# A change to a kernel

A Trainium2 kernel in raw Bass. Each change is traced through the code before it is run; then its result is given, and at the end why.

## The inputs

From the reference program:

~~~python
kernel_name = 'mk_sandwich_d2_jaxref_r8_0720e9'
~~~

The reference program's inputs, by name, type and shape:

~~~text
L0_attn_h: float32 [2, 512, 256]
L0_attn_wq: float32 [2048, 256]
L0_attn_bq: float32 [2048]
L0_attn_wk: float32 [2048, 256]
L0_attn_bk: float32 [2048]
L0_attn_wv: float32 [2048, 256]
L0_attn_bv: float32 [2048]
L0_attn_wo: float32 [256, 2048]
L0_attn_bo: float32 [256]
L0_attn_ln_g: float32 [256]
L0_attn_ln_b: float32 [256]
L0_ffn_gate_W_packed: int32 [2048, 128]
L0_ffn_gate_scales: float32 [2048, 8]
L0_ffn_up_W_packed: int32 [2048, 128]
L0_ffn_up_scales: float32 [2048, 8]
L0_ffn_down_W_packed: int32 [256, 1024]
L0_ffn_down_scales: float32 [256, 64]
L1_attn_W_qkv: float32 [768, 256]
L1_attn_W_out: float32 [256, 256]
L1_ffn_lut: float32 [16]
L1_ffn_gate_idx: int32 [688, 256]
L1_ffn_up_idx: int32 [688, 256]
L1_ffn_down_idx: int32 [256, 688]
~~~

## The kernel

This version passes the check below. Parts that the changes do not touch are left out, as marked.

~~~python
from contextlib import ExitStack
import concourse.bass as bass
from concourse import mybir
ALU = mybir.AluOpType
ACT = mybir.ActivationFunctionType
AX_X = mybir.AxisListType.X
F32 = mybir.dt.float32
F16 = mybir.dt.float16
BF16 = mybir.dt.bfloat16
FP8 = mybir.dt.float8e4
I32 = mybir.dt.int32
U16 = mybir.dt.uint16
U8 = mybir.dt.uint8
P = 128
B, S, D = 2, 512, 256
TPB = S // P
KC = D // P
HEADS, DK = 16, 128
# ... lines 19 to 21 left out
X_SCALE = 16.0
W_SCALE = 256.0
# ... lines 24 to 41 left out
NIBBLES = 2
# ... lines 43 to 56 left out
FFN_SCALE = 1 / W_SCALE
ATT1_SCALE = OUT1_SCALE / (ATT_SCALE * W_SCALE)
INTER = 688
I_TILES = -(-INTER // P)
LUT = 16
# ... lines 62 to 64 left out
DOWN_COLS = I_TILES * D
HALF = P // 2
# ... lines 67 to 74 left out
GATE_PAIRS = -(-GU_COLS // 512)
UNIT = S // 2
A_UNITS = 2 * B
ROWS_OF = ((0, TPB), (TPB, 2 * TPB), (TPB, TPB + 2), (TPB + 2, 2 * TPB))
# ... lines 79 to 85 stand in the diff
          (3, 0, "y"), (3, 2, "y"), (3, 3, "y"))
SHIFTED = tuple(e for e in EVENTS if e[:2] in ((0, 0), (0, 1), (1, 0), (1, 2), (2, 0), (2, 2)))
COPIED = ((0, 0), (0, 1), (3, 0))
SUMS = ((0, 0), (0, 1), (1, 3), (2, 3), (3, 0), (3, 2), (3, 3))
# ... lines 90 to 92 left out
def sandwich(nc, x_in, per_head, bqT, bkT, bvT, bo, gT, bT, ropes, w1T, packed, scales, codes, lut, out):
    with ExitStack() as ctx:
# ... lines 95 to 98 left out
        bank = [ctx.enter_context(nc.psum_tensor(f"bank{i}", [P, 512], F32)) for i in range(8)]
        acc_bank, row_bank, proj_bank, o_bank = bank[0:2], bank[2:6], bank[6], bank[7]
        S_bank, T_bank = row_bank[0:2], row_bank[2:4]
        x = sb("x", [P, B * TPB, D], F32)
        xa = sb("xa", [P, B * TPB, D], F32)
        nrm = sb("nrm", [P, B * TPB, D], F32)
        stats = sb("stats", [P, B * TPB, 6], F32)
        mv = sb("mv", [P, B * TPB, 2], F32)
        mv0 = sb("mv0", [P, B, TPB, 2], F32)
# ... lines 108 to 148 left out
        spread = sb("spread", [P, LUT // 2, P], F16)
# ... lines 150 to 164 left out
        gel = turned[:, 0, 0:2, :]
        inter = turned[:, 0, 2:4, :]
# ... lines 167 to 171 left out
        ih = [qkh[:, i, 0, :] for i in range(2)]
        il = [qkl[:, i, 0, :] for i in range(2)]
        G_bank, U_bank = S_bank, T_bank
        side_bank = bank[6:8]
# ... lines 176 to 182 left out
        spare16 = spare[:, :, :].rearrange("p f s -> p (f s)").bitcast(F16).rearrange("p (e i n) -> p e i n", i=2, n=512)
        r16 = [a[:, :, :].rearrange("p w s -> p (w s)").bitcast(F16).rearrange("p (e i n) -> p e i n", i=2, n=512) for a in (rr, rope)]
        hot = [[spare16[:, e, :, :] for e in range(4)] + [a[:, e, :, :] for a in r16 for e in range(2)],
               [vh, vl, oh, ol, qkh[:, :, 1, :], qkl[:, :, 1, :]] + [hot_more[:, i, :, :] for i in range(2)]]
# ... lines 187 to 192 stand in the diff
        fh = [w.rearrange("p (c n) -> p c n", c=NIBBLES) for w in wh[0:3]]
        fl = [w.rearrange("p (c n) -> p c n", c=NIBBLES) for w in wl[0:3]]
        s_x = [sem("s_x0"), sem("s_x1")]
# ... lines 196 to 218 left out
        a_w2 = sem("a_w2")
# ... lines 220 to 222 left out
        t_up = sem("t_up")
        t_down = sem("t_down")
        a_gelu = sem("a_gelu")
        d_inter = sem("d_inter")
        a_ih = sem("a_ih")
        g_il = sem("g_il")
        t_qkv = sem("t_qkv")
        a_expo = sem("a_expo")
# ... lines 231 to 305 left out
        def q_piece(j):
            c0 = j // 3 * Q_COLS
            return j % 3, slice(c0, c0 + Q_COLS)
        def lookup(s):
            c0, n = CHUNKS[s // 2]
            rows = slice(s % 2 * HALF, (s % 2 + 1) * HALF)
# ... lines 312 to 318 left out
        def row_slice(part):
            return slice(*ROWS_OF[part])
        def y_halves(phase, part):
            passes = [e[:2] for e in SHIFTED if e[2] == "y"]
            return sum(len(rows_of(q)) // 2 for _, q in passes[:passes.index((phase, part))])
        def x_pass(phase, part):
            return [e[:2] for e in SHIFTED if e[2] == "x"].index((phase, part))
# ... lines 326 to 336 stand in the diff
        def out_bank(u):
            return side_bank[(0, 1, 0, 1)[u]]
        def tokens(u):
            return slice(u * UNIT, (u + 1) * UNIT)
# ... lines 341 to 351 stand in the diff
            return n + 1 - (n >= JOINT[0])
        def hidden_columns(n):
            if n not in JOINT:
                return slice(0, S), None
            return (None, slice(0, S)) if n < RUN4 else (slice(0, UNIT), slice(UNIT, S))
# ... lines 357 to 375 left out
        def _(sp):
# ... lines 377 to 424 left out
            sp.wait_ge(d_acc, B)
            sp.wait_ge(g_w32, 2 * NIBBLES)
            for s in range(LOOKUPS):
# ... lines 428 to 430 left out
                for h in range(2):
                    sp.dma_start(idx[h * HALF:(h + 1) * HALF, s % 4, 0:n], codes[rows, c0:c0 + n]).then_inc(s_idx[s % 4], 16)
# ... lines 433 to 438 left out
        def _(pool):
# ... lines 440 to 453 left out
            pool.tensor_tensor(twice[:, :], identf[:, 0:HALF], identf[:, HALF:P], ALU.add).then_inc(g_twice, 1)
            def residual(i):
# ... lines 456 to 460 left out
                pool.tensor_tensor(xa[:, t, :], xa[:, t, :], bo_row[:, :], ALU.add).then_inc(g_res, 1)
            def rotate(u):
# ... lines 463 to 472 left out
                for w, part in enumerate((low, high)[0:1 if u == 0 else 2]):
                    pool.tensor_tensor(rr[low, w, :], cos_a[part], sin_b[part], ALU.subtract)
                    pool.tensor_tensor(rr[high, w, :], cos_b[part], sin_a[part], ALU.add).then_inc(g_rot, 1)
            def low_qk(u):
# ... lines 477 to 480 left out
                for w in range(2):
                    pool.wait_ge(a_qkh, 2 * u + w + 1)
                    pool.tensor_tensor(qkl[:, p, w, :], rr[:, w, :], qkh[:, p, w, :], ALU.subtract).then_inc(g_qkl, 1)
# ... lines 484 to 489 left out
            def scaled(j):
# ... lines 491 to 493 left out
                for c in range(NIBBLES):
                    code = bits_of(j // 2)[:, c, j % 2, :].bitcast(FP8)
                    pool.tensor_tensor(w32[j % 3][:, c, :], code, scl[:, j % 4, :], ALU.mult).then_inc(g_w32, 1)
            def low_inter(n):
                pool.wait_ge(a_ih, n + 1)
# ... lines 499 to 502 left out
                if joint is not None:
                    pool.wait_ge(g_il, n)
                    if own is not None:
                        last.then_inc(g_own, 1)
                        pool.wait_ge(g_own, 1 + (n == JOINT[-1]))
                    last = pool.tensor_tensor(ih[n % 2][high, joint], inter[low, n % 2, joint], ih[n % 2][low, joint], ALU.subtract)
                last.then_inc(g_il, 1)
                if joint is not None:
                    pool.wait_ge(g_il, n + 1)
            def clear_pads(pair):
                pool.wait_ge(a_w2, 2 * pair + 2)
# ... lines 514 to 517 left out
            def weights_of(u):
# ... lines 519 to 522 left out
                if u < 2:
                    pool.wait_ge(d_ksum, u + 1)
                    pool.tensor_tensor(den, rows, k_sum, ALU.mult).then_inc(g_den, 1)
                pool.wait_ge(d_cum, u + 1)
                pool.tensor_tensor(num, rows, kv_sum, ALU.mult).then_inc(g_num, 1)
            def rstd_of(phase, part, what):
                n, rows = event(phase, part, what), row_slice(part)
                scale = 1.0 if what == "x" or (phase, part) in COPIED else ATT1_SCALE if phase == 2 else FFN_SCALE
                pool.wait_ge(d_var, n + 1)
                pool.tensor_scalar(var_eps[:, rows], mv[:, rows, 1], LN_EPS / scale ** 2, None, ALU.add).then_inc(g_var, 1)
                pool.wait_ge(g_var, n + 1)
                pool.tensor_tensor(rstd[:, rows], var_eps[:, rows], minus_half[:, rows], ALU.pow).then_inc(g_rstd, 1)
                pool.wait_ge(g_rstd, n + 1)
            def low_att(u):
# ... lines 537 to 539 left out
                pool.tensor_tensor(attl[u % 2], att, atth[u % 2], ALU.subtract).then_inc(g_attl, 1)
# ... lines 541 to 555 left out
            for m in range(M_TILES):
# ... lines 557 to 559 left out
                if m == 1:
                    rstd_of(1, 0, "x")
# ... lines 562 to 566 left out
                if m == 8:
                    rstd_of(1, 2, "y")
                    low_att(1)
                if m == 9:
                    rstd_of(1, 2, "x")
                if m == 10:
                    rstd_of(2, 0, "y")
                if m == 11:
                    rstd_of(2, 0, "x")
# ... lines 576 to 580 left out
            for m in range(I_TILES):
                if m == 1:
                    low_att(2)
                if m == 2:
                    weights_of(3)
# ... lines 586 to 591 stand in the diff
                if m == 0:
# ... lines 593 to 606 stand in the diff
            for dst, src in ((ln_g, gT), (ln_b, bT), (bias_q, bqT), (bias_k, bkT), (bias_v, bvT)):
                act.dma_start(dst[:, :], src).then_inc(s_ln if dst in (ln_g, ln_b) else s_small, 16)
            act.dma_start(rope[:, :, :], ropes.rearrange("f p s -> p f s")).then_inc(s_rope, 16)
            act.wait_ge(g_const, 7)
# ... lines 611 to 613 left out
            def normal_x0(b, what):
                i = 1 if what == "nrm" else 2 + b
                dst, done = (nrm, a_nrm0) if what == "nrm" else (xa, a_xa)
# ... lines 617 to 620 left out
                last.then_inc(done, 1)
# ... lines 622 to 624 left out
            def sums_of(phase, part):
                if (phase, part) in COPIED:
                    return [nrm[:, t, :] for t in rows_of(part)]
                if phase == 2:
                    return [side_bank[t // 2 % 2][:, t % 2 * D:t % 2 * D + D] for t in rows_of(part)]
# ... lines 630 to 638 left out
            def high_xT0(b, cs=range(KC)):
                for c in cs:
                    act.wait_ge(d_xT, place(b) * KC + c + 1)
                    act.activation(xTh[:, c, b * S:(b + 1) * S], xT[:, c, :], ACT.Copy).then_inc(a_xTh, 1)
            def high_w(j):
                act.wait_ge(s_w[j % 4], 16 * (j // 4 + 1))
                act.activation(w_high(j), stage[:, j % 4, :], ACT.Copy, scale=W_SCALE).then_inc(a_wh, 1)
            def table(func, i):
                act.activation(unread[:, i:i + 1], eps_ln[:, :], func)
# ... lines 648 to 659 left out
            def high_p(u, q):
                b, h, p = head(u)
                if q == 0:
                    act.wait_ge(d_rinv, u + 1)
                    act.activation(rscaled[:, p, :], rinv[:, p, :], ACT.Copy, scale=P_SCALE).then_inc(a_rinv, 1)
# ... lines 665 to 667 left out
                act.activation(row_parts[q][:, :, 0, :], row_bank[q][:, 0:(q + 1) * P].rearrange("p (k n) -> p k n", n=P),
                               ACT.Copy, scale=rscaled[:, p, q:q + 1]).then_inc(a_ph, 1)
            def high_qk(u, w):
# ... lines 671 to 677 left out
                act.activation(qkh[:, p, w, :], rr[:, w, :], ACT.Copy).then_inc(a_qkh, 1)
            def high_v(u):
                b, h, p = head(u)
                act.wait_ge(t_v, u + 1)
                act.activation(vh[:, p, :], o_bank[:, :], ACT.Copy, scale=1 / (X_SCALE * W_SCALE)).then_inc(a_vh, 1)
# ... lines 683 to 716 left out
            def to_bytes(j):
# ... lines 718 to 720 left out
                act.activation(byte[:, j % 4, :], raw[:, j % 4, :], ACT.Copy).then_inc(a_byte, 1)
            def spread_entry(e):
                act.wait_ge(d_lut, 3)
                act.wait_ge(g_twice, 1)
                act.activation(spread[:, e, 0:HALF], twice[:, :], ACT.Copy, scale=lut_own[:, e:e + 1])
                act.activation(spread[:, e, HALF:P], twice[:, :], ACT.Copy, scale=lut_rest[:, e:e + 1]).then_inc(a_lut, 1)
            def high_fp4(j):
                w, cols = q_piece(j)
                act.wait_ge(g_w32, NIBBLES * (j + 1))
                act.activation(fh[w][:, :, cols], w32[j % 3][:, :, :], ACT.Copy, scale=W_SCALE * FP4_AS_FP8).then_inc(a_fh, 1)
            def high_xT(phase, b, cs=range(KC)):
                for c in cs:
                    act.wait_ge(t_xT, TURNS.index((phase, b)) * KC + c + 1)
                    act.activation(xTh[:, c, b * S:(b + 1) * S], turn_bank(phase, b, c)[:, :], ACT.Copy, scale=X_SCALE).then_inc(a_xTh, 1)
            def high_half(phase, u):
                act.wait_ge(t_xT, half_turn(phase, u) + 1)
                act.activation(xTh[:, :, tokens(u)], half_bank(phase, u)[:, :].rearrange("p (c n) -> p c n", n=UNIT),
                               ACT.Copy, scale=X_SCALE).then_inc(a_xTh, 1)
            def to_idx16(pair):
# ... lines 740 to 745 left out
                if pair >= 2:
                    act.wait_ge(d_hot, 2 * (pair - 1))
                act.activation(idx16[pair % 2][:, :, 0:n], idx[:, s:s + 2, 0:n], ACT.Copy).then_inc(a_idx16, 1)
# ... lines 749 to 756 stand in the diff
                    act.wait_ge(d_inter, n - 1)
                act.activation(gel[0:rows, n % 2, :], G_bank[n % 2][0:rows, :], func,
                               scale=1 / (X_SCALE * W_SCALE)).then_inc(a_gelu, 1)
            def gated(n, func, rows=P, between=lambda: None):
                if n:
                    gate_of(n, func, rows)
                between()
                act.wait_ge(d_inter, n + 1)
# ... lines 765 to 774 stand in the diff
                    act.activation(pos[:, w, :], qkv_bank(u, w)[:, :], ACT.Relu, scale=1 / (X_SCALE * W_SCALE))
                    act.activation(expo[:, w, :], qkv_bank(u, w)[:, :], ACT.Exp, scale=1 / (X_SCALE * W_SCALE)).then_inc(a_expo, 1)
            def high_att(u):
# ... lines 778 to 780 left out
                act.activation(atth[u % 2], att, ACT.Copy).then_inc(a_atth, 1)
            act.wait_ge(d_vec, 5)
            for s in STEPS:
                if s == UNITS + 1:
                    gate_of(0, ACT.Gelu_apprx_tanh)
# ... lines 786 to 824 left out
            def between_second(m):
# ... lines 826 to 838 left out
                if m == 12:
                    high_half(2, 2)
            for m in range(M_TILES):
# ... lines 842 to 844 left out
                if m == 3:
                    high_half(2, 0)
                    high_half(2, 1)
                if m == 4:
                    exponents(0)
                if m == 6:
                    exponents(1)
                if m == 11:
                    normal_y(2, 0)
                if m == 12:
                    exponents(2)
                    normal_x(2, 0)
                if m == 13:
                    high_half(3, 0)
# ... lines 859 to 866 stand in the diff
                if m == 4:
                    normal_x(2, 2)
                if m == 5:
                    high_half(3, 2)
            table(ACT.Silu, 2)
            for m in range(I_TILES):
                gated(RUN3 + m, ACT.Silu, i_rows(m), lambda: between_third(m))
# ... lines 874 to 884 stand in the diff
                for h in range(2):
                    dve.memset(entry[h * HALF:(h + 1) * HALF, e:e + 1], float(2 * e + h)).then_inc(d_entry, 1)
            dve.wait_ge(d_entry, LUT)
            def spread_of(phase, part, what, src):
                n = event(phase, part, what)
                for t, rows in zip(rows_of(part), src):
                    last = dve.bn_stats(stats[:, t, :], rows)
                last.then_inc(d_bn, 1)
                gathered(phase, part, what)
# ... lines 894 to 899 left out
            def normalised(part, dst, src):
                for t, to, rows in zip(rows_of(part), dst, src):
                    last = dve.tensor_scalar(to, rows, mv[:, t, 0:1], rstd[:, t:t + 1], ALU.subtract, ALU.mult)
# ... lines 903 to 908 left out
            def shifted(phase, part, what):
                n, rows = event(phase, part, what), row_slice(part)
                dve.wait_ge(g_rstd, n + 1)
                dve.scalar_tensor_tensor(out=shift[:, rows], in0=mv[:, rows, 0], scalar=-1.0, in1=rstd[:, rows],
                                         op0=ALU.mult, op1=ALU.mult).then_inc(d_shift, 1)
# ... lines 914 to 945 left out
            def turned_x0(b, cs=range(KC)):
                for c in cs:
                    dve.wait_ge(t_xT, place(b) * KC + c + 1)
                    dve.tensor_scalar(xT[:, c, :], (proj_bank if b == OTHER else T_bank[c])[:, :], ln_g[:, c:c + 1], ln_b[:, c:c + 1],
                                      ALU.mult, ALU.add).then_inc(d_xT, 1)
            def low_xT0(b, cs=range(KC)):
                for c in cs:
                    dve.wait_ge(a_xTh, place(b) * KC + c + 1)
                    dve.tensor_tensor(xTl[:, c, b * S:(b + 1) * S], xT[:, c, :], xTh[:, c, b * S:(b + 1) * S],
                                      ALU.subtract).then_inc(d_xTl, 1)
# ... lines 956 to 971 left out
            for v in (ln_g, ln_b):
                dve.tensor_scalar(v[:, :], v[:, :], X_SCALE, None, ALU.mult).then_inc(d_vec, 1)
# ... lines 974 to 979 left out
            for v, scale in ((bias_v, P_SCALE), (bias_q, X_SCALE * W_SCALE), (bias_k, X_SCALE * W_SCALE)):
                dve.tensor_scalar(v[:, :], v[:, :], scale, None, ALU.mult).then_inc(d_vec, 1)
# ... lines 982 to 1006 left out
            def rotate(u, w):
# ... lines 1008 to 1015 left out
                dve.scalar_tensor_tensor(out=turned[:, p, 2 * w:2 * w + 2, :], in0=both, scalar=bias, in1=rope[:, :, :],
                                         op0=ALU.add, op1=ALU.mult).then_inc(d_rope, 1)
            def rotated_first():
# ... lines 1019 to 1021 left out
                dve.tensor_tensor(rr[HALF:P, 1, :], cos_b[HALF:P], sin_a[HALF:P], ALU.add).then_inc(d_rot, 1)
# ... lines 1023 to 1026 left out
            def low_p(u, q):
                b, h, p = head(u)
                dve.wait_ge(a_ph, TPB * u + q + 1)
                dve.scalar_tensor_tensor(out=row_parts[q][:, :, 1, :],
                                         in0=row_bank[q][:, 0:(q + 1) * P].rearrange("p (k n) -> p k n", n=P),
                                         scalar=rscaled[:, p, q:q + 1], in1=row_parts[q][:, :, 0, :],
                                         op0=ALU.mult, op1=ALU.subtract).then_inc(d_pl, 1)
            def low_v(u):
                b, h, p = head(u)
                dve.wait_ge(a_vh, u + 1)
                dve.scalar_tensor_tensor(out=vl[:, p, :], in0=o_bank[:, :], scalar=1 / (X_SCALE * W_SCALE), in1=vh[:, p, :],
                                         op0=ALU.mult, op1=ALU.subtract).then_inc(d_vl, 1)
            def low_o(u):
                b, h, p = head(u)
                dve.wait_ge(a_oh, u + 1)
                dve.scalar_tensor_tensor(out=ol[:, p, :], in0=o_bank[:, :], scalar=bias_v[:, h:h + 1], in1=oh[:, p, :],
                                         op0=ALU.add, op1=ALU.subtract).then_inc(d_ol, 1)
            def step(s):
# ... lines 1045 to 1090 left out
                if s in (DONE + 5, DONE + 6):
                    t = 2 * (s - DONE - 5)
                    dve.wait_ge(a_y, t // 2 + 1)
                    dve.tensor_tensor(x[:, t:t + 2, :], x[:, t:t + 2, :], nrm[:, t:t + 2, :], ALU.add).then_inc(d_x0, 1)
# ... lines 1095 to 1100 left out
            def block_out(phase, part):
                if (phase, part) in COPIED:
                    return row_tiles(nrm, part)
                return [row_tile(side_bank if phase == 2 else acc_bank, t) for t in rows_of(part)]
# ... lines 1105 to 1113 left out
            def joined(phase, part):
                rows = row_slice(part)
                dve.tensor_tensor(x[:, rows, :], x[:, rows, :], nrm[:, rows, :], ALU.add).then_inc(d_x, 1)
            def add(phase, part):
                dve.wait_ge(g_rstd, event(phase, part, "y") + 1)
                if (phase, part) in COPIED:
                    normalised(part, row_tiles(nrm, part), row_tiles(nrm, part)).then_inc(d_y, 1)
                    dve.wait_ge(d_y, 1)
                else:
                    normalised(part, row_tiles(nrm, part), block_out(phase, part)).then_inc(d_acc, 1)
                    dve.wait_ge(d_acc, SUMS.index((phase, part)) + 1)
                joined(phase, part)
# ... lines 1126 to 1134 left out
            def attention_sums(b):
                dve.wait_ge(t_op, UNITS if b == FIRST else DONE)
                dve.wait_ge(g_res, B * TPB)
                take_sums(0, b, 1 / (P_SCALE * W_SCALE))
            def low_fp4(j):
                w, cols = q_piece(j)
                dve.wait_ge(a_fh, j + 1)
                dve.scalar_tensor_tensor(out=fl[w][:, :, cols], in0=w32[j % 3][:, :, :], scalar=W_SCALE * FP4_AS_FP8,
                                         in1=fh[w][:, :, cols], op0=ALU.mult, op1=ALU.subtract).then_inc(d_fl, 1)
            def low_xT(phase, b, cs=range(KC)):
                for c in cs:
                    dve.wait_ge(a_xTh, TURNS.index((phase, b)) * KC + c + 1)
                    dve.scalar_tensor_tensor(out=xTl[:, c, b * S:(b + 1) * S], in0=turn_bank(phase, b, c)[:, :], scalar=X_SCALE,
                                             in1=xTh[:, c, b * S:(b + 1) * S],
                                             op0=ALU.mult, op1=ALU.subtract).then_inc(d_xTl, 1)
            def low_half(phase, u):
                dve.wait_ge(a_xTh, half_turn(phase, u) + 1)
                dve.scalar_tensor_tensor(out=xTl[:, :, tokens(u)],
                                         in0=half_bank(phase, u)[:, :].rearrange("p (c n) -> p c n", n=UNIT), scalar=X_SCALE,
                                         in1=xTh[:, :, tokens(u)], op0=ALU.mult, op1=ALU.subtract).then_inc(d_xTl, 1)
            def lut_halves():
# ... lines 1156 to 1164 left out
                dve.tensor_tensor(lut_rest[:, :], lut_own[:, :], lut_h[:, :], ALU.subtract).then_inc(d_lut, 1)
# ... lines 1166 to 1176 left out
            def product_of(n):
                dve.wait_ge(a_gelu, n + 1)
                if n >= 2:
                    dve.wait_ge(g_il, n - 1)
                own, joint = hidden_columns(n)
                if own is not None:
                    dve.wait_ge(t_up, ups(n))
# ... lines 1184 to 1190 left out
                last.then_inc(d_inter, 1)
            def feature(u, w):
                dve.wait_ge(a_expo, 2 * u + w + 1)
                if u >= 2:
                    dve.wait_ge(g_num, u - 1)
                dve.scalar_tensor_tensor(out=phi[u % 2][:, w, :], in0=expo[:, w, :], scalar=1.0, in1=pos[:, w, :],
                                         op0=ALU.min, op1=ALU.add).then_inc(d_phi, 1)
            def weighted(u):
                dve.wait_ge(t_qkv, qkv_done(u, 2))
                dve.wait_ge(d_phi, 2 * u + 1)
                dve.scalar_tensor_tensor(out=kv, in0=qkv_bank(u, 2)[:, :], scalar=ATT_SCALE / (X_SCALE * W_SCALE),
                                         in1=phi[u % 2][:, 0, :], op0=ALU.mult, op1=ALU.mult).then_inc(d_kv, 1)
                dve.wait_ge(d_kv, u + 1)
            def key_sums(u):
                keys = phi[u % 2][:, 0, :]
                dve.wait_ge(d_phi, 2 * u + 1)
                if u % 2:
                    dve.wait_ge(d_ksum, u)
                    dve.tensor_tensor(keys[:, firsts], keys[:, firsts], k_sum[:, lasts], ALU.add).then_inc(d_carry, 1)
# ... lines 1210 to 1214 left out
                dve.tensor_tensor_scan(k_sum, ones, keys, 0.0, ALU.mult, ALU.add).then_inc(d_ksum, 1)
            def value_sums(u):
                if u % 2:
                    dve.wait_ge(d_cum, u)
                    dve.tensor_tensor(kv[:, firsts], kv[:, firsts], kv_sum[:, lasts], ALU.add).then_inc(d_carry, 1)
# ... lines 1220 to 1222 left out
                dve.tensor_tensor_scan(kv_sum, ones, kv, 0.0, ALU.mult, ALU.add).then_inc(d_cum, 1)
            def weights_of(u):
# ... lines 1225 to 1227 left out
                dve.tensor_tensor(den, phi[u % 2][:, 1, :], k_sum, ALU.mult).then_inc(d_weights, 1)
            def guarded(u):
# ... lines 1230 to 1233 left out
                dve.tensor_scalar(den, den, CUM_EPS, None, ALU.add).then_inc(d_den, 1)
# ... lines 1235 to 1238 left out
            def attend(u):
# ... lines 1240 to 1243 left out
                dve.tensor_tensor(att, num, den, ALU.mult).then_inc(d_att, 1)
# ... lines 1245 to 1268 left out
            for m in range(M_TILES):
# ... lines 1270 to 1288 left out
                hits_beside(m)
                if m == 12:
                    dve.memset(ones[:, 0:UNIT], 1.0).then_inc(d_ones, 1)
# ... lines 1292 to 1297 stand in the diff
                    spread_of(1, 0, "y", block_out(1, 0))
                    entries_hit(HIT_AT[RUN2 + m], 0)
                    shifted(1, 0, "y")
# ... lines 1301 to 1312 left out
                if m == 5:
                    dve.wait_ge(d_ones, 3)
                    feature(0, 0)
                    weighted(0)
                    feature(0, 1)
                    key_sums(0)
                    value_sums(0)
                if m == 6:
                    feature(1, 0)
# ... lines 1322 to 1330 left out
                if m == 8:
                    dve.wait_ge(t_down, RUN2 + RUN2_HALF)
                    spread_of(1, 2, "y", block_out(1, 2))
# ... lines 1334 to 1344 left out
                if m == 10:
                    dve.wait_ge(t_out1, 2)
                    spread_of(2, 0, "y", block_out(2, 0))
# ... lines 1348 to 1350 left out
                    low_half(2, 2)
                    spread_of_x(2, 0)
                if m == 12:
# ... lines 1354 to 1360 stand in the diff
                    low_half(3, 1)
                if m == 14:
                    key_sums(2)
                    weights_of(2)
# ... lines 1365 to 1368 left out
            for m in range(I_TILES):
                product_of(RUN3 + m)
                if m == 0:
                    dve.wait_ge(t_down, RUN3)
                    spread_of(1, 3, "y", block_out(1, 3))
                    inverted(2, 1)
                    add(1, 3)
# ... lines 1376 to 1379 left out
                if m == 1:
                    feature(3, 0)
                    weighted(3)
                    key_sums(3)
                    feature(3, 1)
# ... lines 1385 to 1388 left out
                    spread_of(2, 2, "y", block_out(2, 2))
# ... lines 1390 to 1394 left out
                if m == 3:
# ... lines 1396 to 1399 left out
                    spread_of(2, 3, "y", block_out(2, 3))
                if m == 4:
                    add(2, 3)
                    spread_of_x(2, 3)
# ... lines 1404 to 1423 stand in the diff
        @block.tensor
        def _(pe):
            def product(dst, lhs, rhs, start, stop, skip=False):
                terms = ((lhs[0], rhs[0]), (lhs[0], rhs[1]), (lhs[1], rhs[0]))
                for i, (l, r) in enumerate(terms):
                    last = pe.matmul(dst, l, r, start=start and i == 0, stop=stop and i == 2, skip_group_check=skip)
                return last
# ... lines 1431 to 1462 left out
            def project(u, w):
# ... lines 1464 to 1474 left out
                for c in range(KC):
                    ws = of_head(h, w, c)
# ... lines 1477 to 1481 left out
            def project_v(u):
# ... lines 1483 to 1487 left out
                for t in range(TPB):
                    for c in range(KC):
                        xs = [a[:, c, b * S + t * P:b * S + (t + 1) * P] for a in (xTh, xTl)]
                        ws = of_head(h, 2, c)
# ... lines 1492 to 1503 left out
            def out_project(u):
                b, h, p = head(u)
                pe.wait_ge(d_ol, u + 1)
                for t in range(TPB):
                    os_ = [a[:, p, t * P:(t + 1) * P] for a in (oh, ol)]
                    ws = of_head(h, 3)
# ... lines 1510 to 1551 left out
            def turn_half(phase, u):
                if u == 3:
                    pe.wait_ge(d_nrm, phase - 1)
                else:
                    pe.wait_ge(a_nrm, x_pass(phase - 1, u if u >= B else 0) + 1)
                for c in range(KC):
                    for t in range(2):
                        last = pe.transpose(half_bank(phase, u)[:, c * UNIT + t * P:c * UNIT + (t + 1) * P],
                                            nrm[:, 2 * u + t, c * P:(c + 1) * P], identf[:, :])
                last.then_inc(t_xT, 1)
            def turned_half(phase, u):
                pe.wait_ge(d_xTl, half_turn(phase, u) + 1)
            def x_parts(tokens, c):
                return [a[:, c, tokens] for a in (xTh, xTl)]
            def even_odd(c):
                return slice(c, D, NIBBLES)
            def look_up(pair):
                pe.wait_ge(a_lut, LUT // 2)
                if pair:
                    pe.wait_ge(a_w2, 2 * pair - 1)
                n = CHUNKS[pair][1]
                for i in range(2):
# ... lines 1574 to 1580 stand in the diff
                        pe.wait_ge(a_w2, 2 * pair)
            def project1(u, i):
                w = (1, 0, 2)[i]
                for f in range(FT):
                    o = (w * FT + f) * P
                    for c in range(KC):
                        last = product(qkv_bank(u, i)[:, f * UNIT:(f + 1) * UNIT], [a[:, c, o:o + P] for a in (w1h, w1l)],
                                       x_parts(tokens(u), c), c == 0, c == KC - 1)
                last.then_inc(t_qkv, 1)
            def out_project1(u):
                pe.wait_ge(g_attl, u + 1)
                for t in range(2):
                    for f in range(FT):
                        o = f * UNIT + t * P
                        ws = [a[:, f, 3 * D:4 * D] for a in (w1h, w1l)]
                        last = product(out_bank(u)[:, t * D:(t + 1) * D], [a[u % 2][:, o:o + P] for a in (atth, attl)], ws,
                                       f == 0, f == FT - 1)
                last.then_inc(t_out1, 1)
            def gate_up(n, weights, beside, k, ws=(0, 1)):
                tiles, columns, _ = pieces_of(n)
                width = S // len(tiles)
                for w in ws:
                    banks, done = ((G_bank, t_gate), (U_bank, t_up))[w]
                    if n >= 2:
                        pe.wait_ge(d_inter if w or n - 2 in JOINT else a_gelu, n - 1)
                    own = [(i, m) for i, m in enumerate(tiles) if w == 0 or n not in JOINT or m < I_TILES - 1]
                    for i, m in own:
# ... lines 1608 to 1613 stand in the diff
            def opens_sum(n, i, t):
                of_unit = n - RUN2 if RUN2 <= n < RUN3 else n - RUN4
                first = of_unit % (RUN2_HALF if n < RUN3 else RUN4_HALF) == 0 if of_unit >= 0 else n in (RUN1, RUN3)
                return first and i == 0 and t % 2 == 0
            def down(n, weights):
                tiles, _, row_tiles = pieces_of(n)
                width = S // len(tiles)
                pe.wait_ge(g_il, n + 1)
                for i, m in enumerate(tiles):
                    ws = weights(2, m, 0)
                    for j, t in enumerate(row_tiles):
                        o = i * width + j * P
                        hs = [a[n % 2][:, o:o + P] for a in (ih, il)]
                        to = acc_bank[t // 2 % 2][:, t % 2 * D:t % 2 * D + D]
                        last = joint_product(to, hs[0], ws) if n in JOINT and m == I_TILES - 1 else product(to, hs, ws, opens_sum(n, i, t), False, skip=True)
                last.then_inc(t_down, 1)
            def joint_product(to, both, ws):
                for w in ws:
                    last = pe.matmul(to, both, w, start=False, stop=False, skip_group_check=True)
                return last
# ... lines 1634 to 1650 stand in the diff
                    if b == 0 and m % 4 == 0 and c == 0:
                        pe.wait_ge(d_fl, m // 4 * 3 + w + 1)
                    if w < 2:
                        return [f[w][:, c, m * P:(m + 1) * P] for f in (fh, fl)]
                    return [f[2][:, m % NIBBLES, m // NIBBLES * D:(m // NIBBLES + 1) * D] for f in (fh, fl)]
                return weights
            def table_weights(b):
                def weights(w, m, c):
                    if w < 2:
                        o = c * C_COLS + (w * FULL + m * P if m < I_TILES - 1 else 2 * FULL)
                        return [a[:, o:o + P] for a in (wh[3], wl[3])]
                    if b == 0 and m % 2 == 0:
                        pe.wait_ge(a_w2, 2 * (GATE_PAIRS + m // 2 + 1))
                    return [a[:, m * D:(m + 1) * D] for a in (w2dh, w2dl)]
                return weights
            def beside_first(k):
                if k == 25:
                    turn_norm(1, 1, even_odd)
                if k in (29, 31):
                    pe.wait_ge(d_xTl, B * len(TURNS))
                    look_up((k - 29) // 2)
            def beside_second(k):
# ... lines 1673 to 1680 stand in the diff
                    project1(0, 0)
                    turned_half(2, 1)
                    project1(0, 1)
                if k == 11:
                    pe.wait_ge(a_expo, 1)
                    project1(0, 2)
                if k == 12:
                    pe.wait_ge(a_expo, 2)
                    project1(1, 0)
                if k == 13:
                    pe.wait_ge(d_kv, 1)
                    project1(1, 1)
                if k == 14:
                    pe.wait_ge(a_expo, 3)
                    project1(1, 2)
                if k == 17:
                    pe.wait_ge(a_expo, 4)
# ... lines 1698 to 1706 stand in the diff
                    turn_half(2, 2)
                if k == 26:
                    turned_half(2, 2)
                    project1(2, 0)
                    project1(2, 1)
                if k == 27:
                    pe.wait_ge(a_expo, 5)
                    project1(2, 2)
# ... lines 1715 to 1721 stand in the diff
                if k == 2:
                    pe.wait_ge(a_w2, LOOKUPS - 1)
                    turn_half(2, 3)
                if k == 3:
                    turned_half(2, 3)
# ... lines 1727 to 1739 stand in the diff
            def beside_fourth(k):
                if k == 3:
                    turn_half(3, 3)
# ... lines 1743 to 1760 left out
            pe.wait_ge(a_w2, 2 * GATE_PAIRS)
            pe.wait_ge(g_pads, 2 * len(JOINT_PAIRS))
            for m in range(I_TILES):
                gate_up(RUN3 + m, table_weights(0), beside_third, 2 * m)
                if m == 1:
                    pe.wait_ge(a_y, y_halves(1, 2) + 1)
                    pe.wait_ge(d_acc, SUMS.index((1, 3)) + 1)
                down(RUN3 + m - 1, table_weights(0) if m else fp4_weights(1))
# ... lines 1769 to 1774 stand in the diff
                    turned_half(3, 3)
                gate_up(RUN4 + m, table_weights(1), beside_fourth, 2 * m)
# ... lines 1777 to 1783 stand in the diff
    from concourse.bass_utils import run_bass_kernel_spmd
    a = {k: np.asarray(v) for k, v in inputs.items()}
    f32 = np.float32
    theta = f32(1.0) / np.power(f32(10000.0), np.arange(0, DK, 2, dtype=f32) / f32(DK))
    angle = (np.arange(S, dtype=np.float32)[None, :] * np.concatenate([theta, theta])[:, None]).astype(np.float64)
    scale = np.where(np.arange(DK)[:, None] < DK // 2, 1.0 / np.sqrt(DK), 1.0) / (X_SCALE * W_SCALE)
    ropes = np.stack([np.cos(angle) * scale, np.sin(angle) * scale]).astype(np.float32)
    def by_half(q, k):
        halves = np.stack([a.reshape(HEADS, NIBBLES, DK // NIBBLES, -1) for a in (q, k)], axis=2)
        return halves[:, 0].reshape(HD, -1), halves[:, 1].reshape(HD, -1)
# ... lines 1794 to 1805 left out
    pad = np.zeros((D, HALF - REST), gate.dtype)
# ... lines 1807 to 1829 left out
~~~

## The check

Each version is built for the chip and then run in the instruction-level simulator with its race detector on. The run must end, and the outputs must be finite and agree with the reference within bounds. A version can fail by a data race, a semaphore race, a deadlock, NaN or inf, wrong values, a read of memory that it has not written, or a refusal by the build. The simulator fills memory that was never written with NaN and refuses most reads of bytes that still belong to an earlier tile.

## Change 1, to the kernel above

~~~diff
--- before.py
+++ after.py
@@ -79,7 +79,9 @@
 RUN1, RUN2, RUN3, RUN4 = 0, M_TILES, B * M_TILES, B * M_TILES + I_TILES
 RUN2_HALF = M_TILES // 2
 RUN4_HALF = I_TILES // 2
-JOINT = (RUN3 + I_TILES - 1, RUN4 + RUN4_HALF - 1, RUN4 + I_TILES - 1)
+RUN4_TILES = ((0, 1), (4, 5), (2, 3))
+JOINT = (RUN3 + I_TILES - 1, RUN4 + 1, RUN4 + RUN4_HALF + 1)
+LAST = RUN4 + I_TILES - 1
 JOINT_PAIRS = (FULL * 2 // 512, (C_COLS + FULL * 2) // 512)
 EVENTS = ((0, 0, "y"), (0, 0, "x"), (0, 1, "y"), (0, 1, "x"), (1, 0, "y"), (1, 0, "x"), (1, 2, "y"), (1, 2, "x"),
           (2, 0, "y"), (2, 0, "x"), (1, 3, "y"), (1, 3, "x"), (2, 2, "y"), (2, 2, "x"), (2, 3, "y"), (2, 3, "x"),
@@ -187,6 +189,7 @@
         pos, expo = prob[:, 0, 0:2, :], prob[:, 0, 2:4, :]
         phi = [prob[:, 1, 2 * i:2 * i + 2, :] for i in range(2)]
         kv, kv_sum, k_sum, num, den, att, ones = [stage[:, i // 2, i % 2 * 512:(i % 2 + 1) * 512] for i in range(7)]
+        halves = [slice(i * UNIT, (i + 1) * UNIT) for i in range(2)]
         firsts, lasts = slice(0, S, UNIT), slice(UNIT - 1, S, UNIT)
         atth = [parts[:, i * S:(i + 1) * S] for i in range(2)]
         attl = [parts[:, (2 + i) * S:(3 + i) * S] for i in range(2)]
@@ -326,11 +329,11 @@
         def turn_bank(phase, b, c):
             return proj_bank if (phase, b) == (1, 0) else side_bank[c]
         def half_bank(phase, u):
-            return side_bank[{(2, 1): 1, (3, 1): 1, (2, 3): 1}.get((phase, u), 0)]
+            return side_bank[{(2, 1): 1, (3, 1): 1}.get((phase, u), 0)]
         def half_turn(phase, u):
             return B * len(TURNS) + HALF_TURNS.index((phase, u))
         def qkv_bank(u, i):
-            return side_bank[((0, 1, 0), (1, 0, 1), (1, 0, 1), (1, 1, 0))[u][i]]
+            return side_bank[((0, 1, 0), (1, 0, 1), (1, 0, 1), (0, 0, 1))[u][i]]
         def qkv_done(u, i):
             order = (0, 2, 1) if u == 3 else (0, 1, 2)
             return 3 * u + order.index(i) + 1
@@ -341,11 +344,12 @@
         def pieces_of(n):
             if RUN2 <= n < RUN3:
                 unit, j = B + (n - RUN2) // RUN2_HALF, (n - RUN2) % RUN2_HALF
+                tiles = (2 * j, 2 * j + 1)
             elif n >= RUN4:
-                unit, j = B + (n - RUN4) // RUN4_HALF, (n - RUN4) % RUN4_HALF
+                unit, tiles = B + (n - RUN4) // RUN4_HALF, RUN4_TILES[(n - RUN4) % RUN4_HALF]
             else:
                 return (n - (n >= RUN3) * RUN3,), slice(0, S), range(TPB)
-            return (2 * j, 2 * j + 1), tokens(unit), range(2 * unit, 2 * unit + 2)
+            return tiles, tokens(unit), range(2 * unit, 2 * unit + 2)
         def i_rows(m):
             return P if m < I_TILES - 1 else HALF
         def ups(n):
@@ -586,6 +590,7 @@
                     rstd_of(2, 2, "y")
                 if m == 3:
                     low_att(3)
+                    rstd_of(2, 2, "x")
                 if m == 5:
                     rstd_of(2, 3, "x")
                 low_inter(RUN3 + m)
@@ -593,14 +598,18 @@
                     rstd_of(1, 3, "y")
                     rstd_of(1, 3, "x")
                 if m == 3:
-                    rstd_of(2, 2, "x")
                     rstd_of(2, 3, "y")
-            for m in range(I_TILES):
+            for m in range(I_TILES - 1):
                 low_inter(RUN4 + m)
+                if m == 1:
+                    rstd_of(3, 0, "y")
                 if m == 3:
-                    rstd_of(3, 0, "y")
-                if m == 4:
                     rstd_of(3, 2, "y")
+            for i in range(2):
+                pool.wait_ge(a_ih, LAST + 1 + i)
+                pool.tensor_tensor(il[LAST % 2][:, halves[i]], inter[:, LAST % 2, halves[i]], ih[LAST % 2][:, halves[i]],
+                                   ALU.subtract).then_inc(g_il, 1)
+            pool.wait_ge(g_il, LAST + 2)
             rstd_of(3, 3, "y")
         @block.scalar
         def _(act):
@@ -749,8 +758,8 @@
             def looked_up(s):
                 c0, n, rows, w_h, w_l = lookup(s)
                 act.wait_ge(t_lut, s + 1)
-                act.activation(w_h, side_bank[1 - s % 2][0:HALF, 0:n], ACT.Copy)
-                act.activation(w_l, side_bank[1 - s % 2][HALF:P, 0:n], ACT.Copy).then_inc(a_w2, 1)
+                act.activation(w_h, side_bank[s % 2][0:HALF, 0:n], ACT.Copy)
+                act.activation(w_l, side_bank[s % 2][HALF:P, 0:n], ACT.Copy).then_inc(a_w2, 1)
             def gate_of(n, func, rows=P):
                 act.wait_ge(t_gate, n + 1)
                 if n >= 2:
@@ -765,10 +774,8 @@
                 if n >= 2:
                     act.wait_ge(t_down, n - 1)
                 act.activation(ih[n % 2][0:rows, :], inter[0:rows, n % 2, :], ACT.Copy).then_inc(a_ih, 1)
-            def exponents(u):
-                if u == 3:
-                    table(ACT.Exp, 3)
-                for w in range(2):
+            def exponents(u, ws=range(2)):
+                for w in ws:
                     act.wait_ge(t_qkv, qkv_done(u, w))
                     if u:
                         act.wait_ge(d_phi, 2 * (u - 1) + w + 1)
@@ -859,8 +866,9 @@
                     high_half(3, 1)
             def between_third(m):
                 if m == 1:
-                    high_half(2, 3)
                     high_att(2)
+                    table(ACT.Exp, 3)
+                    exponents(3, (0,))
                 if m == 3:
                     normal_y(2, 2)
                     high_att(3)
@@ -874,11 +882,16 @@
                 if m == 0:
                     weights_of_pair(LOOKED_UP_AT[RUN3])
                     weights_of_pair(LOOKED_UP_AT[RUN3 + 1])
+                    high_half(2, 3)
                 if m == 1:
-                    exponents(3)
-                    table(ACT.Silu, 2)
-            for m in range(I_TILES):
+                    exponents(3, (1,))
+                    table(ACT.Silu, 4)
+            for m in range(I_TILES - 1):
                 gated(RUN4 + m, ACT.Silu, P, lambda: high_half(3, 3) if m == 1 else None)
+            gate_of(LAST, ACT.Silu)
+            for i in range(2):
+                act.wait_ge(d_inter, LAST + 1 + i)
+                act.activation(ih[LAST % 2][:, halves[i]], inter[:, LAST % 2, halves[i]], ACT.Copy).then_inc(a_ih, 1)
         @block.vector
         def _(dve):
             for e in range(LUT // 2):
@@ -1292,6 +1305,8 @@
                     dve.memset(ones[:, UNIT:UNIT + 1], 0.0).then_inc(d_ones, 1)
                     dve.memset(ones[:, UNIT + 1:S], 1.0).then_inc(d_ones, 1)
             for m in range(M_TILES):
+                if m == 13:
+                    feature(2, 0)
                 product_of(RUN2 + m)
                 if m == 0:
                     dve.wait_ge(t_down, RUN2)
@@ -1354,7 +1369,6 @@
                     shifted(2, 0, "x")
                     hits_beside(RUN2 + m)
                 if m == 13:
-                    feature(2, 0)
                     weighted(2)
                     feature(2, 1)
                     low_half(3, 0)
@@ -1404,20 +1418,28 @@
                     low_half(3, 2)
                 if m == 5:
                     norm(2, 3)
-            for m in range(I_TILES):
+            for m in range(I_TILES - 1):
                 product_of(RUN4 + m)
                 if m == 0:
                     dve.wait_ge(t_down, RUN4)
                     take_sums(3, 0, FFN_SCALE)
                     low_half(3, 3)
+                if m == 1:
+                    spread_of(3, 0, "y", block_out(3, 0))
+                if m == 2:
+                    add(3, 0)
                 if m == 3:
-                    spread_of(3, 0, "y", block_out(3, 0))
-                if m == 4:
-                    add(3, 0)
                     dve.wait_ge(t_down, RUN4 + RUN4_HALF)
                     spread_of(3, 2, "y", block_out(3, 2))
-                if m == 5:
+                if m == 4:
                     add(3, 2)
+            dve.wait_ge(a_gelu, LAST + 1)
+            dve.wait_ge(g_il, LAST - 1)
+            for i in range(2):
+                dve.wait_ge(t_up, ups(LAST) + i)
+                dve.scalar_tensor_tensor(out=inter[:, LAST % 2, halves[i]], in0=U_bank[LAST % 2][:, halves[i]],
+                                         scalar=1 / (X_SCALE * W_SCALE), in1=gel[:, LAST % 2, halves[i]],
+                                         op0=ALU.mult, op1=ALU.mult).then_inc(d_inter, 1)
             dve.wait_ge(t_down, RUN4 + I_TILES)
             spread_of(3, 3, "y", block_out(3, 3))
             add(3, 3)
@@ -1574,7 +1596,7 @@
                     for e in range(LUT // 2):
                         if e % 4 == 0:
                             pe.wait_ge(d_hot, 2 * pair + e // 4 + 1)
-                        last = pe.matmul(side_bank[1 - i][:, 0:n], spread[:, e, :], hot[pair % 2][e][:, i, 0:n],
+                        last = pe.matmul(side_bank[i][:, 0:n], spread[:, e, :], hot[pair % 2][e][:, i, 0:n],
                                          start=e == 0, stop=e == LUT // 2 - 1)
                     last.then_inc(t_lut, 1)
                     if i == 0 and pair:
@@ -1608,6 +1630,8 @@
                         for c in range(KC):
                             last = product(banks[n % 2][:, i * width:(i + 1) * width], weights(w, m, c),
                                            x_parts(columns, c), c == 0, c == KC - 1)
+                        if n == LAST and w and i == 0:
+                            last.then_inc(done, 1)
                     if own:
                         last.then_inc(done, 1)
                     beside(k + w)
@@ -1634,17 +1658,14 @@
             def last_down(n, weights):
                 tiles, _, row_tiles = pieces_of(n)
                 for hidden, terms, ready in ((ih, (0, 1), a_ih), (il, (0,), g_il)):
-                    pe.wait_ge(ready, n + 1)
                     for i, m in enumerate(tiles):
+                        pe.wait_ge(ready, n + 1 + i)
                         ws = weights(2, m, 0)
                         for j, t in enumerate(row_tiles):
                             o = i * UNIT + j * P
                             to = acc_bank[t // 2 % 2][:, t % 2 * D:t % 2 * D + D]
-                            if m < I_TILES - 1:
-                                for term in terms:
-                                    last = pe.matmul(to, hidden[n % 2][:, o:o + P], ws[term], start=False, stop=False, skip_group_check=True)
-                            elif hidden is il:
-                                last = joint_product(to, ih[n % 2][:, o:o + P], ws)
+                            for term in terms:
+                                last = pe.matmul(to, hidden[n % 2][:, o:o + P], ws[term], start=False, stop=False, skip_group_check=True)
                 last.then_inc(t_down, 1)
             def fp4_weights(b):
                 def weights(w, m, c):
@@ -1673,8 +1694,9 @@
                 if k in (1, 3, 5, 7):
                     look_up(2 + k // 2)
                 if k == 8:
+                    pe.wait_ge(a_w2, 11)
+                    turn_half(2, 0)
                     pe.wait_ge(a_w2, 12)
-                    turn_half(2, 0)
                     turn_half(2, 1)
                 if k == 9:
                     turned_half(2, 0)
@@ -1698,9 +1720,10 @@
                     pe.wait_ge(d_kv, 2)
                     look_up(6)
                 if k == 19:
+                    pe.wait_ge(a_w2, 13)
+                    out_project1(0)
+                if k == 21:
                     pe.wait_ge(a_w2, 14)
-                    out_project1(0)
-                if k == 20:
                     out_project1(1)
                 if k == 25:
                     pe.wait_ge(a_y, y_halves(2, 0) + 2)
@@ -1715,7 +1738,7 @@
                 if k == 28:
                     pe.wait_ge(a_expo, 6)
                     turn_half(3, 0)
-                if k == 29:
+                if k == 30:
                     pe.wait_ge(d_kv, 3)
                     turn_half(3, 1)
             def beside_third(k):
@@ -1727,13 +1750,11 @@
                     project1(3, 0)
                     pe.wait_ge(a_w2, LOOKUPS)
                     project1(3, 2)
-                    pe.wait_ge(a_expo, 7)
-                    project1(3, 1)
-                if k == 4:
+                if k == 5:
+                    pe.wait_ge(a_expo, 8)
+                    out_project1(2)
+                if k == 9:
                     pe.wait_ge(d_kv, 4)
-                    out_project1(2)
-                if k == 8:
-                    pe.wait_ge(a_expo, 8)
                     out_project1(3)
                 if k == 10:
                     turn_half(3, 2)
@@ -1769,6 +1790,9 @@
                 if m == 0:
                     look_up(7)
                     look_up(8)
+                if m == 1:
+                    pe.wait_ge(a_expo, 7)
+                    project1(3, 1)
             turned_half(3, 2)
             for m in range(I_TILES):
                 if m == RUN4_HALF:
@@ -1777,7 +1801,7 @@
                 if m == 1:
                     pe.wait_ge(d_acc, SUMS.index((3, 0)) + 1)
                 down(RUN4 + m - 1, table_weights(m > 0))
-            last_down(RUN4 + I_TILES - 1, table_weights(1))
+            last_down(LAST, table_weights(1))
 def kernel(**inputs):
     import numpy as np
     import concourse.bacc as bacc
~~~

### Trace

1. Hunks in order.
 - JOINT becomes RUN3+5, RUN4+1, RUN4+4. LAST and RUN4_TILES are new, and `halves` holds two 256-column slices.
 - half_bank(2,3) moves to side bank 0, and qkv_bank(3) becomes (0,0,1). pieces_of takes its RUN4 tiles from the table.
 - Pool: rstd_of moves, the RUN4 loop is shortened, and il of LAST is written in two halves (g_il).
 - Act: lookup banks swapped, exponents split, high_half(2,3) moved, table calls moved, ih of LAST in halves (a_ih).
 - Vector: feature(2,0) and the spread and add of (3,0) come earlier, and the product of LAST is in halves (d_inter).
 - PE: lookup bank swap, an extra t_up increment for LAST, new last_down waits, and shifted beside_* places.

2. Numbers. The hidden M_TILES looks like 16 (k reaches 31 in the first and second runs), so RUN3=32, RUN4=38, LAST=43, JOINT=(37,39,42). pieces_of gives 38:(0,1), 39:(4,5), 40:(2,3), 41:(0,1), 42:(4,5), 43:(2,3). Tile 5 is second at 39 and 42, matching hidden_columns' joint slice(UNIT,S). `opens_sum` opens at 38 and 41 (of_unit % 3 == 0, i == 0), whose first tile is 0, so no joint product should have opened the sum.

3. Joint waits. gate_up(41) has n-2=39 in JOINT and waits d_inter>=40. For g_own, 39 gives 1 and 42 gives 2, and `1 + (n == JOINT[-1])` asks for 1 and then 2. These agree. The old joint branch of last_down has no more work, since LAST has tiles 2 and 3.

4. Lookup banks. look_up(p) starts after a_w2>=2p-1, when s=2p-2 on bank 0 has been read, and writes i=0 to bank 0. Before i=1 stands `pe.wait_ge(a_w2, 2 * pair)`, which frees bank 1. At k=8, a_w2>=11 means s=10 on bank 0 is out before turn_half(2,0); 12 covers bank 1. At k=19, 13 covers bank 0 for out_project1(0), and 14 at k=21 covers bank 1. Vector waits t_out1>=2 after product(26), whose inputs come before k=21. Both banks are covered.

5. Unit 3 in side banks.
 - turn_half(2,3) writes bank 0 after a_w2>=17, and s=16 was on bank 0.
 - project1(3,0) writes bank 0 after turned_half(2,3). project1(3,2) writes bank 1 after a_w2>=18.
 - exponents(3,(0,)) gives a_expo 7, then project1(3,1) rewrites bank 0.
 - out_project1(2), bank 0, waits a_expo>=8. out_project1(3), bank 1, waits d_kv>=4.
 
 qkv_done(3,·) is 10, 12, 11 for i=0,1,2, and PE issues 0, 2, 1. These match.

6. Is there a cycle there? Act in gated(33) needs t_qkv 10, given at k=3, which needs only the low_half(2,3) chain. PE then does down(32) and waits a_expo 7. Act goes on to ih(33), using product(33) and t_down 32, then waits t_qkv 12 from project1(3,1). Vector reaches product(33) before feature(3,0). No printed line closes a loop. The placement of low_half(2,3) is left out.

7. feature(2,0) now stands before product(29). It needs a_expo 5, thus t_qkv 7 at k=26, inside gate_up(29) after its gate half. That asks a_gelu 28 and no product(29). It can proceed.

8. turn_half(3,1) moves from k=29 to k=30, while low_half(3,1) and high_half(3,1) stay in the m==13 blocks of Vector and Act. If k is 2m, PE reaches k=30 in gate_up(31) after its gate part. That asks a_gelu>=30, i.e. gelu(29), issued before Act's m==13 block. down(29) needs il(29), whose product precedes the Vector block. d_kv 3 is given by weighted(2) earlier in the block. There is a stall but no cycle.

9. Phase 3 sums. After product(41) Vector waits t_down>=41, which is down(40), needing g_il 41. Unit 2 uses acc_bank[0] while down(41) writes acc_bank[1]. Pool's rstd_of(3,0) and (3,2) follow the new Vector places. Both proceed.

10. Counts at LAST. ups(43)=43. The first tile's up product raises t_up to 43, the second's to 44, and Vector waits 43 then 44. d_inter goes to 44, 45; a_ih and g_il likewise; last_down waits n+1+i = 44, 45. Each is exact.

11. ih and il reuse at LAST. Act's former `act.wait_ge(t_down, n - 1)` is gone for 43. Could it overwrite ih[1] under down(41)? d_inter 44 follows t_up 43, raised by a matmul issued after down(41), and the Trainium skill's TensorE page says matmuls start and complete in program order. Act is therefore behind down(41), and Pool is behind Act. inter[1] is guarded by g_il>=42, gel[1] by a_gelu>=44. SBUF holds.

12. PSUM at LAST. U_bank[1] is one of row_bank, [P,512] F32, exactly one 2 KiB bank. PE writes `banks[n % 2][:, i * width:(i + 1) * width]` with width 256: tile 2 into columns 0..255, then `if n == LAST and w and i == 0: last.then_inc(done, 1)`, then six further matmuls for tile 3 into columns 256..511 of the same bank. Vector passes `dve.wait_ge(t_up, ups(LAST) + i)` at 43 and reads `U_bank[LAST % 2][:, halves[0]]`, all partitions. What orders that read after tile 3's matmuls? a_gelu>=44 comes from t_gate 44, raised before the up products begin. g_il>=42 is earlier still. No wait holds either side: PE does not wait for d_inter before tile 3, and t_up 44 is asked only for the second half.

13. Are disjoint columns enough? The Trainium skill's PSUM page says a TensorE write and a VectorE read of one bank and quadrant at once raise PSUM_COLLISION even at disjoint columns, and that the guard must be by bank and quadrant. Six 256-column matmuls last about 0.65 us, and Silu over 512 columns takes a similar time after t_gate while tile 2's up products run, so the overlap is also plausible in time. Elsewhere gate_up increments only after both tiles of a bank, so this is the new exposure.

14. Weighing. Side-bank moves, counts and the joint reordering hold on printed lines, and values look right. The fault is the Vector read of U_bank[1] columns 0..255 beside PE's writes to columns 256..511, unordered on every schedule. The forecast is a PSUM bank conflict; the remaining doubt is whether the detector flags disjoint columns here.

Verdict before the run: it fails with a data race (chance of passing: 17 in 100).

### Result

The version failed with a data race.

~~~text
PsumBankConflict: PSUM bank conflict (core 0): DVE READ(bank5) and the earlier PE WRITE(bank5) both use PSUM bank 5, partitions 0-31, and nothing orders them: the earlier instruction is PE instruction #4126 and engine DVE is only synchronized with PE instructions through #4120.
Prior Instruction I-9413 :  PE Matmult out=[dt.float32@bank5_set+256:[[512, 128], [1, 256]]] in=[dt.float16@xTh_set+1792:[[2048, 128], [1, 256]], dt.float16@w_all_l_set+14720:[[16384, 128], [1, 128]]] start_tensor_calc=False stop_tensor_calc=True tile_size=(128, 128) tile_position=(0, 0)  update:S[t_up]++1
Current Instruction I-4516 : DVE TensorScalarPtr wait:S[t_up]>=43 out=[dt.float32@turned_set+1536:[[4096, 128], [1, 256]]] in=[dt.float32@bank5_set:[[512, 128], [1, 256]], 0.000244140625, dt.float32@turned_set+512:[[4096, 128], [1, 256]]] op0=AluOpType.mult reverse0=False op1=AluOpType.mult reverse1=False apply_transpose=False is_tensor_scalar_addr=False is_scalar_tensor_tensor=True is_tensor_tensor_scan=False negate_second_output=False  update:S[d_inter]++1
~~~

## Trying a fix

Step 12 found it: DVE's `t_up` >= 43 reaches PE only through #4120, while #4126 writes bank 5 from +256. The halves need separate banks. `side_bank[0]` serves: `turned_half(3, 3)` already puts its readers before LAST; `U_bank[0]` would need another wait.

~~~diff
--- before.py
+++ after.py
@@ -191,4 +191,5 @@
         kv, kv_sum, k_sum, num, den, att, ones = [stage[:, i // 2, i % 2 * 512:(i % 2 + 1) * 512] for i in range(7)]
         halves = [slice(i * UNIT, (i + 1) * UNIT) for i in range(2)]
+        last_up = [U_bank[LAST % 2], side_bank[0]]
         firsts, lasts = slice(0, S, UNIT), slice(UNIT - 1, S, UNIT)
         atth = [parts[:, i * S:(i + 1) * S] for i in range(2)]
@@ -1438,5 +1439,5 @@
             for i in range(2):
                 dve.wait_ge(t_up, ups(LAST) + i)
-                dve.scalar_tensor_tensor(out=inter[:, LAST % 2, halves[i]], in0=U_bank[LAST % 2][:, halves[i]],
+                dve.scalar_tensor_tensor(out=inter[:, LAST % 2, halves[i]], in0=last_up[i][:, halves[i]],
                                          scalar=1 / (X_SCALE * W_SCALE), in1=gel[:, LAST % 2, halves[i]],
                                          op0=ALU.mult, op1=ALU.mult).then_inc(d_inter, 1)
@@ -1629,5 +1630,5 @@
                     for i, m in own:
                         for c in range(KC):
-                            last = product(banks[n % 2][:, i * width:(i + 1) * width], weights(w, m, c),
+                            last = product((last_up[i] if n == LAST and w else banks[n % 2])[:, i * width:(i + 1) * width], weights(w, m, c),
                                            x_parts(columns, c), c == 0, c == KC - 1)
                         if n == LAST and w and i == 0:
~~~

The first half is now read from bank 5 after its last matmul, and the second from bank 6 after `t_up` 44. Counts and columns stay. The new risk is an unfinished reader of bank 6: `low_half(3, 3)` waits for `high_half(3, 3)`, and PE waits for it before `gate_up(41)`. A left-out user of that bank, or a later fault in `last_down`, is the remaining doubt. Chance of passing: 88 in 100.

The patched version passed the check.

The run confirms the patched lines; the patched version was not run on a chip. The patch cures the fault: the first half stays in bank 5, and PE writes the second half to bank 6. It adds no wait and keeps Vector's early start, at the price of using bank 6 once more. Raising `t_up` only once, after tile 3, with both of Vector's waits at 43, would also order the read, but would give up that early start.

## Why change 1 failed

The Trainium skill's PSUM page gives the rule: a TensorE write and a VectorE read of one bank and quadrant at once collide even at disjoint columns, so the guard goes by bank and quadrant. Before the change, `gate_up` raised `t_up` for LAST only after the whole up product. On a chip an overlap would raise `PSUM_COLLISION` and can corrupt the read, so harm is possible there (not run).

The trace in hindsight. The forecast was right, and for the right cause. Step 12 decided it, and step 13 supplied the bank rule. Recounted, LAST 43, `ups(LAST)` 43 and the matmul time of 0.65 us (256/2.4 + 2.5 ns, six times, with the array warm) hold. The result settles step 14's doubt: the checker does flag disjoint columns. Step 2's value of 16 for `M_TILES` was inferred from the range of k, since the line that sets it is left out; the message's `S[t_up]>=43` agrees with it. Step 6 left the place of `low_half(2,3)` open, and the patched version, which leaves those lines alone, ran without a deadlock.

To carry over. When a change splits one semaphore increment into two so that a consumer may start on half of a PSUM tile, check whether the producer still writes the same bank in the same quadrants. Disjoint columns do not separate any two of TensorE, VectorE and ScalarE there; another bank, another quadrant or a wait does.
